# Recurrence step: where the state's diagonal is built, how its spread through the TensorEngine is divided, and how the vector engine's first product consumes it

A Trainium2 kernel in raw Bass, reviewed for correctness before it was run.

## The reference

~~~python
import numpy as np
import jax
import jax.numpy as jnp
def _softmax(x, axis=-1):
    return jax.nn.softmax(x, axis=axis)
def _gelu(x):
    return jax.nn.gelu(x, approximate=True)
def _silu(x):
    return jax.nn.silu(x)
def _sigmoid(x):
    return jax.nn.sigmoid(x)
def _layernorm(x, axis=-1, eps=1e-05):
    m = jnp.mean(x, axis=axis, keepdims=True)
    v = jnp.var(x, axis=axis, keepdims=True)
    return (x - m) / jnp.sqrt(v + eps)
def _scatter_add(tgt, idx, src, axis=0):
    return tgt.at[idx].add(src)
def _segment_sum(src, seg, n):
    return jax.ops.segment_sum(src, seg, n)
kernel_name = 'mk_adaln_ffn_d1_seqx_r4_ef16b6'
def setup_inputs(seed: int=0):
    np.random.seed(seed)
    _w = jnp.asarray
    def _rec_inputs():
        import jax
        import jax.numpy as jnp
        _rk = jax.random.key(seed)
        x = -7.109e-05 + 0.9999 * jax.random.normal(jax.random.fold_in(_rk, 1), (2, 1024, 256), jnp.float32)
        _lenS = 1024 - jax.random.randint(jax.random.fold_in(_rk, 7), (2,), 0, max(1, 1024 // 4) + 1, jnp.int32)
        _lenS2 = 1024 - jax.random.randint(jax.random.fold_in(_rk, 8), (2,), 0, max(1, 1024 // 4) + 1, jnp.int32)
        cond_1024 = -0.00356592 + 0.997978 * jax.random.normal(jax.random.fold_in(_rk, 11), (2, 256), jnp.float32)
        return (x, cond_1024)
    x, cond_1024 = _rec_inputs()
    def _L0_cond_setup():
        import jax, jax.numpy as jnp
        import numpy as np
        import math
        N, T, D, H = (128, 128, 256, 256)
        key = jax.random.key(seed)
        k1, k2, k3, k4 = jax.random.split(key, 4)
        x = jax.random.normal(k1, (N, T, D), dtype=jnp.float32)
        h0 = jax.random.normal(k2, (N, H), dtype=jnp.float32)
        Wx = jax.random.normal(k3, (D, H), dtype=jnp.float32) / math.sqrt(D)
        Wh = jax.random.normal(k4, (H, H), dtype=jnp.float32) / math.sqrt(H)
        b = jnp.zeros((H,), dtype=jnp.float32)
        return {'x': x, 'h0': h0, 'Wx': Wx, 'Wh': Wh, 'b': b}
    _L0_cond_all = _L0_cond_setup()
    _L0_cond_in = {k: v for k, v in _L0_cond_all.items() if k in ('Wx', 'Wh', 'b')}
    del _L0_cond_all
    def _L0_ffn_setup():
        import jax, jax.numpy as jnp
        import numpy as np
        TOP_K = 4
        key = jax.random.key(seed)
        ks = jax.random.split(key, 8)
        B, S, D, I, E = (4, 512, 256, 128, 16)
        scale = 0.05
        return {'x': jax.random.normal(ks[0], (B, S, D), dtype=jnp.float32), 'router_w': jax.random.normal(ks[1], (E, D), dtype=jnp.float32) * scale, 'w1_w': jax.random.normal(ks[2], (E, I, D), dtype=jnp.float32) * scale, 'w1_b': jax.random.normal(ks[3], (E, I), dtype=jnp.float32) * scale, 'w2_w': jax.random.normal(ks[4], (E, D, I), dtype=jnp.float32) * scale, 'w2_b': jax.random.normal(ks[5], (E, D), dtype=jnp.float32) * scale, 'w3_w': jax.random.normal(ks[6], (E, I, D), dtype=jnp.float32) * scale, 'w3_b': jax.random.normal(ks[7], (E, I), dtype=jnp.float32) * scale}
    _L0_ffn_all = _L0_ffn_setup()
    _L0_ffn_in = {k: v for k, v in _L0_ffn_all.items() if k in ('router_w', 'w1_w', 'w1_b', 'w2_w', 'w2_b', 'w3_w', 'w3_b')}
    del _L0_ffn_all
    return {'x': x, 'cond_1024': cond_1024, 'L0_cond_Wx': _L0_cond_in['Wx'], 'L0_cond_Wh': _L0_cond_in['Wh'], 'L0_cond_b': _L0_cond_in['b'], 'L0_ffn_router_w': _L0_ffn_in['router_w'], 'L0_ffn_w1_w': _L0_ffn_in['w1_w'], 'L0_ffn_w1_b': _L0_ffn_in['w1_b'], 'L0_ffn_w2_w': _L0_ffn_in['w2_w'], 'L0_ffn_w2_b': _L0_ffn_in['w2_b'], 'L0_ffn_w3_w': _L0_ffn_in['w3_w'], 'L0_ffn_w3_b': _L0_ffn_in['w3_b']}
def reference(x, cond_1024, L0_cond_Wx, L0_cond_Wh, L0_cond_b, L0_ffn_router_w, L0_ffn_w1_w, L0_ffn_w1_b, L0_ffn_w2_w, L0_ffn_w2_b, L0_ffn_w3_w, L0_ffn_w3_b):
    import jax
    import jax.numpy as jnp
    def _L0_cond_ref(x, h0, Wx, Wh, b):
        import jax, jax.numpy as jnp
        import numpy as np
        import math
        N, T, D, H = (128, 128, 256, 256)
        xw = jnp.einsum('ntd,dh->nth', x, Wx) + b
        def step(h_prev, xw_t):
            h_next = jnp.tanh(xw_t + h_prev @ Wh)
            return (h_next, h_next)
        _, hs = jax.lax.scan(step, h0, jnp.swapaxes(xw, 0, 1))
        return jnp.swapaxes(hs, 0, 1)
    def _L0_ffn_ref(x, router_w, w1_w, w1_b, w2_w, w2_b, w3_w, w3_b):
        import jax, jax.numpy as jnp
        import numpy as np
        TOP_K = 4
        B, S, D = x.shape
        E = router_w.shape[0]
        K = TOP_K
        scores = jax.nn.softmax(jnp.einsum('bsd,ed->bse', x, router_w), axis=-1)
        top_scores, sel = jax.lax.top_k(scores, K)
        sel_flat = sel.reshape(B, S * K)
        ts_flat = top_scores.reshape(B, S * K)
        idxs = jnp.argsort(sel_flat, axis=-1, stable=True)
        ts = jnp.take_along_axis(ts_flat, idxs, axis=-1)
        tok = idxs // K
        xs = jnp.take_along_axis(x, tok[:, :, None], axis=1)
        T = S * K // E
        xs = xs.reshape(B, E, T, D).transpose(1, 0, 2, 3).reshape(E, B * T, D)
        h1 = jnp.einsum('end,eid->eni', xs, w1_w) + w1_b[:, None, :]
        h3 = jnp.einsum('end,eid->eni', xs, w3_w) + w3_b[:, None, :]
        h = jax.nn.silu(h1) * h3
        out = jnp.einsum('eni,edi->end', h, w2_w) + w2_b[:, None, :]
        out = out.reshape(E, B, T, D).transpose(1, 0, 2, 3).reshape(B, S * K, D)
        out = out * ts[:, :, None]
        res = jax.vmap(lambda t, o: jnp.zeros((S, D), x.dtype).at[t].add(o))(tok, out)
        return res
    x = x + _L0_ffn_ref(_L0_cond_ref(x, cond_1024, L0_cond_Wx, L0_cond_Wh, L0_cond_b), L0_ffn_router_w, L0_ffn_w1_w, L0_ffn_w1_b, L0_ffn_w2_w, L0_ffn_w2_b, L0_ffn_w3_w, L0_ffn_w3_b)
    return x
_drawn_inputs = setup_inputs
def setup_inputs(seed=0):
    import zlib
    import numpy as np
    out = dict(_drawn_inputs(seed))
    spreads = {'L0_cond_b': (0.0, 0.533)}
    factors = {'cond_1024': 8.0,
     'L0_cond_Wh': 2.705,
     'L0_ffn_w1_w': 2.677,
     'L0_ffn_w1_b': 8.0,
     'L0_ffn_w2_b': 4.789,
     'L0_ffn_w3_b': 8.0}
    for name, (base, spread) in spreads.items():
        noise = np.random.default_rng([zlib.crc32(name.encode()), seed]).standard_normal(out[name].shape)
        drawn = base * np.exp(spread * noise) if base else spread * noise
        out[name] = jnp.asarray(drawn.astype(out[name].dtype))
    for name, factor in factors.items():
        out[name] = (out[name] * factor).astype(out[name].dtype)
    return out
~~~

## The kernel before

This version passed the check below.

~~~python
from contextlib import ExitStack
import concourse.bass as bass
from concourse import mybir
P = 128
NB, T, D, E, I, K = 2, 1024, 256, 16, 128, 4
DC = D // P
GW = D // 4
BLK = 128
NBLK = T // BLK
BT = BLK * NB
NTOK = NB * T
TILES = NTOK // P
SHARE = T * K // E
SHARE_BITS = SHARE.bit_length() - 1
SMALLEST = 2.0 ** -126
UPPER = -1 << 12
CHAINS = DC * 2 * NB
COLS = DC * NB
NUDGE = 2.0 ** -24 * (1 + 2.0 ** -10)
TANH_NUM = (-2.76076847742355e-16, 2.00018790482477e-13, -8.60467152213735e-11, 5.12229709037114e-08,
            1.48572235717979e-05, 6.37261928875436e-04, 4.89352455891786e-03)
TANH_DEN = (1.19825839466702e-06, 1.18534705686654e-04, 2.26843463243900e-03, 4.89352518554385e-03)
TANH_BOUND = 7.99881172180175781
TANH_SMALL = 0.0004
ROW_LINKS, PRODUCT_LINKS, SUM_LINKS, TANH_LINKS = 37, 5, 22, 8
assert SHARE == 1 << SHARE_BITS
def program(nc, xT, x_tok, h0, WxT, WhT, b, rw, w1, w1_b, w2, w2_b, w3, w3_b, ident, tri, par, iota, out):
    f32, i32, u32 = mybir.dt.float32, mybir.dt.int32, mybir.dt.uint32
    ACT = mybir.ActivationFunctionType
    ALU = mybir.AluOpType
    AX = mybir.AxisListType
    with ExitStack() as ctx:
        def sbuf(name, shape, dt=f32):
            return ctx.enter_context(nc.sbuf_tensor(name, shape, dt))
        def psum(name):
            return ctx.enter_context(nc.psum_tensor(name, [P, 512], f32))
        def sem(name):
            return ctx.enter_context(nc.semaphore(name))
        identity = sbuf("identity", [P, P])
        router = sbuf("router", [P, DC, E])
        up = sbuf("up", [P, E, 2, DC, I])
        up_b = sbuf("up_b", [P, 2, E])
        down = sbuf("down", [P, E, D])
        down_b = sbuf("down_b", [E, D])
        earlier = sbuf("earlier", [P, P])
        same = sbuf("same", [P, P])
        expert_no = sbuf("expert_no", [P, E])
        consts = sbuf("consts", [P, len(TANH_NUM) + len(TANH_DEN) + 1])
        ones = sbuf("ones", [P, P])
        one = sbuf("one", [P, 1])
        states = sbuf("states", [P, DC, NTOK])
        prev = sbuf("prev", [P, DC, BT])
        parts = sbuf("parts", [P, 3, COLS])
        small = sbuf("small", [P, 12, COLS])
        pre, clipped, sq, num, den, inv, neg_den, quot, rem, is_small, kept, rest_of = (small[:, i] for i in range(12))
        silu = sbuf("silu", [P, 2, BT])
        hidden = sbuf("hidden", [P, E, NTOK])
        logits = sbuf("logits", [P, TILES, E])
        probs = sbuf("probs", [P, TILES, E])
        stat = sbuf("stat", [P, 3, TILES])
        top = sbuf("top", [P, TILES, 8])
        top_i = sbuf("top_i", [P, TILES, 8], u32)
        top_f = sbuf("top_f", [P, TILES, 8])
        chosen = sbuf("chosen", [P, E, TILES])
        place = sbuf("place", [P, E, TILES])
        place_i = sbuf("place_i", [P, E, TILES], i32)
        dealt = sbuf("dealt", [P, K, TILES])
        comb = sbuf("comb", [P, TILES, E])
        comb_t = sbuf("comb_t", [P, 2, E])
        flat_hidden = hidden[:].rearrange("p e n -> p (e n)")
        taken = [0]
        def take(size):
            taken[0] += size
            assert taken[0] <= E * NTOK
            return flat_hidden[:, taken[0] - size:taken[0]]
        xw = take(DC * NTOK).rearrange("p (o n) -> p o n", o=DC)
        wx, wx_hi, wx_lo = (take(DC * D).rearrange("p (o k) -> p o k", o=DC) for _ in range(3))
        wh, wh_hi, wh_lo = (take(CHAINS * P).rearrange("p (o m) -> p o m", o=DC) for _ in range(3))
        bias = take(DC)
        first_scratch = taken[0]
        x_row = take(2 * NTOK).rearrange("p (s n) -> p s n", s=2)
        x_hi, x_lo, row_ph, row_pl, row_s, row_e, row_t, row_v = (take(NTOK) for _ in range(8))
        row_bit = take(NTOK).bitcast(i32)
        taken[0] = first_scratch
        diag = take(3 * COLS * P).rearrange("p (a j m) -> p a j m", a=3, j=COLS)
        pair_size = CHAINS * (P + 1) * 2
        sums = [take(pair_size) for _ in range(2)]
        drops = take(CHAINS * P * 2)
        ph, pl, s_, e_, tmp, v_, nothing = (take(CHAINS * P) for _ in range(7))
        bit = take(CHAINS * P).bitcast(i32)
        flat_states = states[:].rearrange("p c n -> p (c n)")
        is_k = flat_states[:, 0:K * E * TILES].rearrange("p (k e t) -> p k e t", k=K, e=E)
        work = flat_states[:, K * E * TILES:2 * K * E * TILES].rearrange("p (k e t) -> p k e t", k=K, e=E)
        comb_T = flat_states[0:E, K * E * TILES:K * E * TILES + 2 * P].rearrange("e (s n) -> e s n", s=2)
        ones_scan = flat_states[:, 2 * K * E * TILES:2 * K * E * TILES + E * TILES]
        up_flat = up[:].rearrange("p e w c i -> p (e w c i)")
        staged = up_flat[:, 0:2 * E * P].rearrange("p (s e n) -> p s e n", s=2, e=E)
        rest = up_flat[:, 2 * E * P:]
        acc = rest[:, 0:4 * D].rearrange("p (s a d) -> p s a d", s=2, a=2)
        x_res = rest[:, 4 * D:6 * D].rearrange("p (s d) -> p s d", s=2)
        result = rest[:, 6 * D:8 * D].rearrange("p (s d) -> p s d", s=2)
        comb_T_all = rest[0:E, 8 * D:8 * D + NTOK]
        spread = [psum("spread0"), psum("spread1"), psum("spread2")]
        h1_ps = [psum("h1_0"), psum("h1_1")]
        h3_ps = [psum("h3_0"), psum("h3_1")]
        lg_ps = psum("lg_ps")
        down_ps = [h1_ps[0], h3_ps[0], h1_ps[1], h3_ps[1]]
        earlier_ps, same_ps = spread[0][:, 0:E * TILES], spread[1][:, 0:E * TILES]
        combT_ps, b2_ps = [*spread, lg_ps], lg_ps[:, 0:D]
        TQ = TILES // len(combT_ps)
        BANKS = len(down_ps)
        PAIRS = E // 2
        rec_loaded, ffn_loaded, row_loaded = sem("rec_loaded"), sem("ffn_loaded"), [sem("row_loaded0"), sem("row_loaded1")]
        row_link, row_added = sem("row_link"), sem("row_added")
        product_link, sum_link, tanh_link, horner_link = sem("product_link"), sem("sum_link"), sem("tanh_link"), sem("horner_link")
        row_bit_ready, row_nudge_ready, bit_ready, nudge_ready = sem("row_bit_ready"), sem("row_nudge_ready"), sem("bit_ready"), sem("nudge_ready")
        guess_ready, g_placed = sem("guess_ready"), sem("g_placed")
        consts_ready, ones_set = sem("consts_ready"), sem("ones_set")
        parts_ready, spread_ready = sem("parts_ready"), sem("spread_ready")
        diag_ready = [sem("diag_ready0"), sem("diag_ready1"), sem("diag_ready2")]
        sq_ready, den_ready, num_ready = sem("sq_ready"), sem("den_ready"), sem("num_ready")
        quot_ready, tanh_ready, prev_ready = sem("quot_ready"), sem("tanh_ready"), sem("prev_ready")
        h1_made, h3_made, silu_made, hidden_made = sem("h1_made"), sem("h3_made"), sem("silu_made"), sem("hidden_made")
        lg_made, lg_copied = sem("lg_made"), sem("lg_copied")
        shifted, exp_made, chosen_ready, counted = sem("shifted"), sem("exp_made"), sem("chosen_ready"), sem("counted")
        dve_step, ones_ready, one_ready = sem("dve_step"), sem("ones_ready"), sem("one_ready")
        tile_staged, comb_staged, combT_made, combT_copied = sem("tile_staged"), sem("comb_staged"), sem("combT_made"), sem("combT_copied")
        b2_made, b2_added, down_made, down_used = sem("b2_made"), sem("b2_added"), sem("down_made"), sem("down_used")
        acc0_step = sem("acc0_step")
        xres_loaded = [sem("xres_loaded0"), sem("xres_loaded1")]
        tile_done, stored = sem("tile_done"), [sem("stored0"), sem("stored1")]
        REC_LOADS, FFN_LOADS = 13, 10
        FREE = 2
        LG_FREE = 1
        def waits(eng, s, value):
            if not isinstance(value, int) or value > 0:
                eng.wait_ge(s, value)
        def is_int(v):
            return isinstance(v, int)
        def tokens(blk):
            return slice(blk * BT, blk * BT + BT) if is_int(blk) else bass.ds(blk * BT, BT)
        block = ctx.enter_context(nc.Block())
        @block.sync
        def _(sp):
            for o in range(DC):
                rows = slice(o * P, o * P + P)
                sp.dma_start(wx[:, o], WxT[rows]).then_inc(rec_loaded, 16)
                for n in range(NB):
                    sp.dma_start(wh[:, o].rearrange("p (c n k) -> p c n k", c=DC, n=NB)[:, :, n],
                                 WhT[rows].rearrange("p (c k) -> p c k", c=DC)).then_inc(rec_loaded, 16)
                sp.dma_start(parts[:, 0, o * NB:o * NB + NB], h0[rows]).then_inc(rec_loaded, 16)
                sp.dma_start(bias[:, o:o + 1], b[rows]).then_inc(rec_loaded, 16)
            sp.dma_start(identity[:], ident).then_inc(rec_loaded, 16)
            sp.dma_start(earlier[:], tri).then_inc(rec_loaded, 16)
            sp.dma_start(same[:], par).then_inc(rec_loaded, 16)
            def load_row(k, slot):
                one_row = slice(k, k + 1) if is_int(k) else bass.ds(k, 1)
                sp.dma_start(x_row[:, slot], xT[one_row, :].to_broadcast([P, NTOK])).then_inc(row_loaded[slot], 16)
            for slot in range(2):
                load_row(slot, slot)
            sp.dma_start(router[:], rw.rearrange("(c p) n -> p c n", p=P)).then_inc(ffn_loaded, 16)
            for w, src in enumerate((w1, w3)):
                for c in range(DC):
                    sp.dma_start(up[:, :, w, c, :], src[c * P:c * P + P].rearrange("p (e i) -> p e i", e=E)).then_inc(ffn_loaded, 16)
            for w, src in enumerate((w1_b, w3_b)):
                sp.dma_start(up_b[:, w, :], src).then_inc(ffn_loaded, 16)
            sp.dma_start(down[:], w2.rearrange("i (e d) -> i e d", e=E)).then_inc(ffn_loaded, 16)
            sp.dma_start(down_b[:], w2_b).then_inc(ffn_loaded, 16)
            sp.dma_start(expert_no[:], iota).then_inc(ffn_loaded, 16)
            with sp.Fori(1, D // 2) as v:
                for slot in range(2):
                    sp.wait_ge(row_added, 2 * v - 1 + slot)
                    load_row(2 * v + slot, slot)
            sp.wait_ge(h3_made, NBLK * E)
            for slot in range(2):
                sp.dma_start(x_res[:, slot], x_tok[slot * P:slot * P + P]).then_inc(xres_loaded[slot], 16)
            def store(tile, slot):
                rows = slice(tile * P, tile * P + P) if is_int(tile) else bass.ds(tile * P, P)
                sp.wait_ge(tile_done, tile + 1)
                sp.dma_start(out[rows], result[:, slot]).then_inc(stored[slot], 16)
            with sp.Fori(0, TILES // 2 - 1) as v:
                for slot in range(2):
                    store(2 * v + slot, slot)
                    sp.wait_ge(stored[slot], 16 * (v + 1))
                    sp.dma_start(x_res[:, slot], x_tok[bass.ds((2 * v + 2 + slot) * P, P)]).then_inc(xres_loaded[slot], 16)
            for slot in range(2):
                store(TILES - 2 + slot, slot)
            for slot in range(2):
                sp.wait_ge(stored[slot], 16 * (TILES // 2))
        @block.tensor
        def _(pe):
            def spread_state(t):
                for a in range(3):
                    pe.wait_ge(diag_ready[a], t + 1)
                    nc.tensor.matmul(spread[a][:, 0:COLS * P], ones[:], diag[:, a].rearrange("p j m -> p (j m)"),
                                     start=True, stop=True).then_inc(spread_ready, 1)
            def up_part(blk, e, part):
                w, half, c = part // (2 * DC), part // DC % 2, part % DC
                cols = slice(half * P, half * P + P)
                ps, used, made = ((h1_ps, silu_made, h1_made), (h3_ps, hidden_made, h3_made))[w]
                if half == 0 and c == 0:
                    waits(pe, used, blk * E + e - 1 + FREE)
                mm = nc.tensor.matmul(ps[e % 2][:, cols], up[:, e, w, c, :], prev[:, c, cols], start=c == 0, stop=c == DC - 1)
                if half == 1 and c == DC - 1:
                    mm.then_inc(made, 1)
            def router_part(blk, j):
                if j == 0:
                    waits(pe, lg_copied, blk + LG_FREE)
                for c in range(DC):
                    mm = nc.tensor.matmul(lg_ps[:, j * E:j * E + E], prev[:, c, j * P:j * P + P], router[:, c, :],
                                          start=c == 0, stop=c == DC - 1)
                if j == 1:
                    mm.then_inc(lg_made, 1)
            pe.wait_ge(ones_set, 1)
            with pe.Fori(0, T) as t:
                spread_state(t)
            pe.wait_ge(ffn_loaded, 16 * FFN_LOADS)
            with pe.Fori(0, NBLK - 1) as blk:
                pe.wait_ge(prev_ready, blk + 1)
                for j in range(2):
                    router_part(blk, j)
                for e in range(E):
                    for part in range(4 * DC):
                        up_part(blk, e, part)
            pe.wait_ge(prev_ready, NBLK)
            for j in range(2):
                router_part(NBLK - 1, j)
            for e in range(E):
                for part in range(4 * DC):
                    up_part(NBLK - 1, e, part)
            pe.wait_ge(chosen_ready, 1)
            flat = chosen[:].rearrange("p e t -> p (e t)")
            nc.tensor.matmul(earlier_ps, earlier[:], flat, start=True, stop=True)
            nc.tensor.matmul(same_ps, same[:], flat, start=True, stop=True).then_inc(counted, 1)
            pe.wait_ge(down_used, BANKS)
            for tile in range(TILES):
                n = tile % TQ * P
                mm = nc.tensor.transpose(combT_ps[tile // TQ][0:E, n:n + P], comb[:, tile, :], identity[:])
                if tile % TQ == TQ - 1:
                    mm.then_inc(combT_made, 1)
            with pe.Fori(0, TILES // 2) as v:
                for slot in range(2):
                    tile = 2 * v + slot
                    pe.wait_ge(tile_staged, tile + 1)
                    for pair in range(PAIRS):
                        bank = down_ps[pair % BANKS]
                        pe.wait_ge(down_used, tile * PAIRS + pair + 1)
                        for q in range(2):
                            mm = nc.tensor.matmul(bank[:, q * D:q * D + D], staged[:, slot, 2 * pair + q, :],
                                                  down[:, 2 * pair + q, :], start=True, stop=True)
                        mm.then_inc(down_made, 1)
                        if pair == BANKS:
                            pe.wait_ge(comb_staged, tile + 1)
                            nc.tensor.matmul(b2_ps, comb_T[:, slot], down_b[:], start=True, stop=True).then_inc(b2_made, 1)
        @block.scalar
        def _(act):
            def silu_of(blk, e):
                waits(act, h1_made, blk * E + e + 1)
                waits(act, hidden_made, blk * E + e - 1 + FREE)
                nc.scalar.activation(silu[:, e % 2], h1_ps[e % 2][:, 0:BT], ACT.Silu, bias=up_b[:, 0, e:e + 1]).then_inc(silu_made, 1)
            def horner(out, coeff):
                for j in range(COLS):
                    ins = nc.scalar.activation(out[:, j:j + 1], sq[:, j:j + 1], ACT.Identity, scale=out[:, j:j + 1], bias=coeff)
                return ins
            NUM, DEN = len(TANH_NUM), len(TANH_DEN)
            def coeff(i):
                return consts[:, i:i + 1]
            act.wait_ge(rec_loaded, 16 * REC_LOADS)
            act.wait_ge(consts_ready, NUM + DEN + 1)
            def nudge_of(out, bit):
                return nc.scalar.activation(out, bit, ACT.Identity, scale=-NUDGE, bias=coeff(NUM + DEN))
            def place(guess):
                x = guess.rearrange("p (h k two) -> p h k two", h=CHAINS, two=2)
                return nc.scalar.copy(x[:, :, 0:P, 1], x[:, :, 1:, 0])
            with act.Fori(0, D) as k:
                for o in range(DC):
                    act.wait_ge(row_bit_ready, DC * k + o + 1)
                    nudge_of(row_t, row_bit).then_inc(row_nudge_ready, 1)
            with act.Fori(0, T) as t:
                act.wait_ge(parts_ready, t + 1)
                for j in range(COLS):
                    ins = nc.scalar.activation(diag[:, 1, j], identity[:], ACT.Identity, scale=parts[:, 1, j:j + 1])
                ins.then_inc(diag_ready[1], 1)
                for i in range(2):
                    act.wait_ge(guess_ready, 2 * t + i + 1)
                    place(sums[i]).then_inc(g_placed, 1)
                act.wait_ge(bit_ready, t + 1)
                nudge_of(tmp, bit).then_inc(nudge_ready, 1)
                act.wait_ge(sq_ready, t + 1)
                nc.scalar.activation(num, sq, ACT.Identity, scale=TANH_NUM[0], bias=coeff(1))
                nc.scalar.activation(den, sq, ACT.Identity, scale=TANH_DEN[0], bias=coeff(NUM + 1)).then_inc(horner_link, 1)
                act.wait_ge(horner_link, t * (NUM - 1) + 1)
                horner(num, coeff(2))
                horner(den, coeff(NUM + 2)).then_inc(horner_link, 1)
                act.wait_ge(horner_link, t * (NUM - 1) + 2)
                horner(num, coeff(3)).then_inc(horner_link, 1)
                horner(den, coeff(NUM + 3)).then_inc(den_ready, 1)
                for i in range(4, NUM):
                    act.wait_ge(horner_link, t * (NUM - 1) + i - 1)
                    ins = horner(num, coeff(i))
                    ins.then_inc(num_ready if i == NUM - 1 else horner_link, 1)
                act.wait_ge(quot_ready, t + 1)
                for j in range(COLS):
                    ins = nc.scalar.activation(rem[:, j:j + 1], quot[:, j:j + 1], ACT.Identity, scale=neg_den[:, j:j + 1], bias=num[:, j:j + 1])
                ins.then_inc(horner_link, 1)
                act.wait_ge(horner_link, t * (NUM - 1) + NUM - 1)
                for j in range(COLS):
                    ins = nc.scalar.activation(quot[:, j:j + 1], rem[:, j:j + 1], ACT.Identity, scale=inv[:, j:j + 1], bias=quot[:, j:j + 1])
                ins.then_inc(tanh_ready, 1)
            act.wait_ge(ffn_loaded, 16 * FFN_LOADS)
            with act.Fori(0, NBLK - 1) as blk:
                nc.scalar.preload_act_table_set("silu_and_others")
                for e in range(E):
                    silu_of(blk, e)
            for e in range(E):
                silu_of(NBLK - 1, e)
                if e == 1:
                    act.wait_ge(shifted, 1)
                    nc.scalar.activation(probs[:], logits[:], ACT.Exp).then_inc(exp_made, 1)
            def stage_hidden(tile, slot):
                cols = slice(tile * P, tile * P + P) if is_int(tile) else bass.ds(tile * P, P)
                nc.scalar.copy(staged[:, slot], hidden[:, :, cols]).then_inc(tile_staged, 1)
            def stage_comb(tile, slot):
                cols = slice(tile * P, tile * P + P) if is_int(tile) else bass.ds(tile * P, P)
                one_tile = slice(tile, tile + 1) if is_int(tile) else bass.ds(tile, 1)
                nc.scalar.copy(comb_t[:, slot], comb[:, one_tile, :].rearrange("p t e -> p (t e)"))
                nc.scalar.copy(comb_T[:, slot], comb_T_all[:, cols]).then_inc(comb_staged, 1)
            act.wait_ge(h3_made, NBLK * E)
            act.wait_ge(hidden_made, NBLK * E + FREE)
            for slot in range(2):
                stage_hidden(slot, slot)
            for i, bank in enumerate(combT_ps):
                act.wait_ge(combT_made, i + 1)
                nc.scalar.copy(comb_T_all[:, i * TQ * P:(i + 1) * TQ * P], bank[0:E, :]).then_inc(combT_copied, 1)
            act.wait_ge(combT_copied, len(combT_ps))
            for slot in range(2):
                stage_comb(slot, slot)
            with act.Fori(1, TILES // 2) as v:
                for slot in range(2):
                    act.wait_ge(down_made, (2 * v + slot - 1) * PAIRS)
                    stage_hidden(2 * v + slot, slot)
                    act.wait_ge(tile_done, 2 * v + slot - 1)
                    stage_comb(2 * v + slot, slot)
        @block.gpsimd
        def _(pool):
            def copy(dst, src):
                ones = one[:]
                while len(ones.shape) < len(dst.shape):
                    ones = ones.unsqueeze(1)
                return nc.gpsimd.tensor_tensor(out=dst, in0=src, in1=ones.to_broadcast(list(dst.shape)), op=ALU.mult)
            for i, value in enumerate(TANH_NUM + TANH_DEN + (NUDGE,)):
                nc.gpsimd.memset(consts[:, i:i + 1], value).then_inc(consts_ready, 1)
            nc.gpsimd.memset(ones[:], 1.0).then_inc(ones_set, 1)
            nc.gpsimd.memset(one[:], 1.0).then_inc(one_ready, 1)
            pool.wait_ge(one_ready, 1)
            pool.wait_ge(rec_loaded, 16 * REC_LOADS)
            with pool.Fori(0, T) as t:
                pool.wait_ge(parts_ready, t + 1)
                nc.gpsimd.tensor_tensor(out=diag[:, 2], in0=identity[:].unsqueeze(1).to_broadcast([P, COLS, P]),
                                        in1=parts[:, 2].unsqueeze(2).to_broadcast([P, COLS, P]), op=ALU.mult).then_inc(diag_ready[2], 1)
            pool.wait_ge(parts_ready, T + 1)
            copy(prev[:], states[:, :, tokens(0)]).then_inc(prev_ready, 1)
            with pool.Fori(1, NBLK) as blk:
                pool.wait_ge(h3_made, blk * E)
                pool.wait_ge(lg_made, blk)
                copy(prev[:], states[:, :, tokens(blk)]).then_inc(prev_ready, 1)
            pool.wait_ge(prev_ready, NBLK)
            nc.gpsimd.memset(ones_scan, 1.0).then_inc(ones_ready, 1)
        @block.vector
        def _(dve):
            done = [0]
            def link(ins):
                done[0] += 1
                ins.then_inc(dve_step, 1)
                dve.wait_ge(dve_step, done[0])
            def links(semaphore, first):
                count = [0]
                def linked(ins):
                    count[0] += 1
                    ins.then_inc(semaphore, 1)
                    dve.wait_ge(semaphore, first + count[0])
                return linked, count
            def tt(out, a, c, op):
                return nc.vector.tensor_tensor(out=out, in0=a, in1=c, op=op)
            def stt(out, a, scalar, c, op0, op1):
                return nc.vector.scalar_tensor_tensor(out=out, in0=a, scalar=scalar, in1=c, op0=op0, op1=op1)
            def halves(hi, lo, x, linked):
                linked(nc.vector.tensor_single_scalar(out=hi.bitcast(i32), in_=x.bitcast(i32), scalar=UPPER, op=ALU.bitwise_and))
                return tt(lo, x, hi, ALU.subtract)
            def sum_error(e, a, ph, s, t, linked):
                linked(tt(e, s, a, ALU.subtract))
                linked(tt(t, s, e, ALU.subtract))
                tt(t, a, t, ALU.subtract)
                linked(tt(e, ph, e, ALU.subtract))
                return tt(e, t, e, ALU.add)
            def add_odd(v, e, pl, t, bit, nudge, linked, out=None):
                linked(tt(v, e, pl, ALU.add))
                bit_made = nc.vector.tensor_single_scalar(out=bit, in_=v.bitcast(i32), scalar=1, op=ALU.bitwise_and)
                nudged = nudge(bit_made)
                linked(tt(e, v, e, ALU.subtract))
                linked(tt(e, pl, e, ALU.subtract))
                linked(stt(e, e, 2.0 ** 126, v, ALU.mult, ALU.mult))
                nudged()
                linked(stt(e, e, 1.0, t, ALU.min, ALU.mult))
                linked(stt(e, e, -NUDGE, v, ALU.max, ALU.mult))
                return tt(v if out is None else out, v, e, ALU.add)
            def input_row(k, slot):
                linked, count = links(row_link, k * ROW_LINKS)
                col = bass.ds(k, 1)
                x = x_row[:, slot]
                linked(halves(x_hi, x_lo, x, linked))
                for o in range(DC):
                    w, hi, lo = wx[:, o, col], wx_hi[:, o, col], wx_lo[:, o, col]
                    linked(nc.vector.tensor_scalar(out=row_ph, in0=x, scalar1=w, scalar2=None, op0=ALU.mult))
                    linked(stt(row_pl, x_hi, hi, row_ph, ALU.mult, ALU.subtract))
                    linked(stt(row_pl, x_hi, lo, row_pl, ALU.mult, ALU.add))
                    linked(stt(row_pl, x_lo, hi, row_pl, ALU.mult, ALU.add))
                    linked(stt(row_pl, x_lo, lo, row_pl, ALU.mult, ALU.add))
                    linked(tt(row_s, xw[:, o], row_ph, ALU.add))
                    linked(sum_error(row_e, xw[:, o], row_ph, row_s, row_t, linked))
                    def nudge(bit_made):
                        bit_made.then_inc(row_bit_ready, 1)
                        return lambda: dve.wait_ge(row_nudge_ready, DC * k + o + 1)
                    linked(add_odd(row_v, row_e, row_pl, row_t, row_bit, nudge, linked))
                    last = tt(xw[:, o], row_s, row_v, ALU.add)
                    if o < DC - 1:
                        linked(last)
                last.then_inc(row_added, 1)
                dve.wait_ge(row_added, k + 1)
                assert count[0] == ROW_LINKS, count
            def by_chain(x):
                return x.rearrange("p (h k) -> p h k", h=CHAINS)
            def pairs(x):
                return x.rearrange("p (h k two) -> p h k two", h=CHAINS, two=2)
            def step(t):
                tt(diag[:, 0], identity[:].unsqueeze(1).to_broadcast([P, COLS, P]),
                   parts[:, 0].unsqueeze(2).to_broadcast([P, COLS, P]), ALU.mult).then_inc(diag_ready[0], 1)
                linked, count = links(product_link, t * PRODUCT_LINKS)
                shape = [P, DC, COLS * P]
                h, h_hi, h_lo = (spread[a][:, 0:COLS * P].unsqueeze(1).to_broadcast(shape) for a in range(3))
                by_o = [x.rearrange("p (o m) -> p o m", o=DC) for x in (ph, pl, s_, e_, tmp)]
                dve.wait_ge(spread_ready, 3 * t + 1)
                tt(by_o[0], h, wh, ALU.mult)
                dve.wait_ge(spread_ready, 3 * t + 2)
                tt(by_o[1], h_hi, wh_hi, ALU.mult)
                linked(tt(by_o[2], h_hi, wh_lo, ALU.mult))
                linked(tt(pl, pl, ph, ALU.subtract))
                dve.wait_ge(spread_ready, 3 * t + 3)
                tt(by_o[3], h_lo, wh_hi, ALU.mult)
                linked(tt(pl, pl, s_, ALU.add))
                tt(by_o[4], h_lo, wh_lo, ALU.mult)
                linked(tt(pl, pl, e_, ALU.add))
                linked(tt(pl, pl, tmp, ALU.add))
                for i in range(CHAINS):
                    ins = nc.vector.tensor_tensor_scan(out=pairs(sums[0])[:, i, 1:, 0], data0=by_chain(ph)[:, i], data1=by_chain(nothing)[:, i],
                                                       initial=0.0, op0=ALU.add, op1=ALU.add)
                ins.then_inc(guess_ready, 1)
                dve.wait_ge(guess_ready, 2 * t + 1)
                assert count[0] == PRODUCT_LINKS, count
                linked, count = links(sum_link, t * SUM_LINKS)
                ph_, pl_, s, e, t_, v, bits = (by_chain(x) for x in (ph, pl, s_, e_, tmp, v_, bit))
                def corrected(guess, better, lo):
                    for j in range(CHAINS):
                        at = j * (P + 1) * 2
                        ins = nc.vector.tensor_tensor_scan(out=better[:, at + 1:at + 1 + 2 * P], data0=guess[:, at:at + 2 * P],
                                                           data1=drops[:, j * 2 * P:(j + 1) * 2 * P], initial=0.0,
                                                           op0=ALU.subtract, op1=ALU.subtract)
                    return ins
                lo = pairs(drops)[:, :, :, 0]
                a, g = pairs(sums[0])[:, :, 0:P, 0], pairs(sums[0])[:, :, 1:, 0]
                linked(sum_error(e, a, ph_, g, t_, linked))
                linked(tt(lo, e, pl_, ALU.add))
                dve.wait_ge(g_placed, 2 * t + 1)
                corrected(sums[0], sums[1], lo).then_inc(guess_ready, 1)
                dve.wait_ge(guess_ready, 2 * t + 2)
                a, g = pairs(sums[1])[:, :, 0:P, 0], pairs(sums[1])[:, :, 1:, 0]
                linked(tt(s, a, ph_, ALU.add))
                linked(sum_error(e, a, ph_, s, t_, linked))
                linked(tt(s, s, g, ALU.subtract))
                linked(tt(e, s, e, ALU.add))
                def nudge(bit_made):
                    bit_made.then_inc(bit_ready, 1)
                    return lambda: dve.wait_ge(nudge_ready, t + 1)
                linked(add_odd(v, e, pl_, t_, bits, nudge, linked, out=lo))
                dve.wait_ge(g_placed, 2 * t + 2)
                linked(corrected(sums[1], sums[0], lo))
                halves_of = pairs(sums[0])[:, :, P, 0].rearrange("p (o c n) -> p o c n", o=DC, c=DC)
                now = bass.ds(t * NB, NB)
                by_batch = [x.rearrange("p (o n) -> p o n", o=DC) for x in (pre, parts[:, 0])]
                linked(tt(by_batch[0], halves_of[:, :, 0], halves_of[:, :, 1], ALU.add))
                linked(tt(by_batch[0], xw[:, :, now], by_batch[0], ALU.add))
                assert count[0] == SUM_LINKS, count
                linked, count = links(tanh_link, t * TANH_LINKS)
                linked(nc.vector.tensor_scalar(out=clipped, in0=pre, scalar1=TANH_BOUND, scalar2=-TANH_BOUND, op0=ALU.min, op1=ALU.max))
                tt(sq, clipped, clipped, ALU.mult).then_inc(sq_ready, 1)
                linked(nc.vector.tensor_single_scalar(out=is_small, in_=clipped, scalar=-TANH_SMALL, op=ALU.is_gt))
                linked(stt(is_small, clipped, TANH_SMALL, is_small, ALU.is_lt, ALU.mult))
                tt(kept, is_small, clipped, ALU.mult)
                nc.vector.tensor_scalar(out=rest_of, in0=is_small, scalar1=-1.0, scalar2=1.0, op0=ALU.mult, op1=ALU.add)
                dve.wait_ge(den_ready, t + 1)
                nc.vector.reciprocal(out=inv, in_=den)
                nc.vector.tensor_scalar(out=neg_den, in0=den, scalar1=-1.0, scalar2=None, op0=ALU.mult)
                dve.wait_ge(num_ready, t + 1)
                linked(tt(num, num, clipped, ALU.mult))
                tt(quot, num, inv, ALU.mult).then_inc(quot_ready, 1)
                dve.wait_ge(tanh_ready, t + 1)
                linked(tt(quot, quot, rest_of, ALU.mult))
                linked(tt(parts[:, 0], quot, kept, ALU.add))
                linked(nc.vector.tensor_copy(states[:, :, now], by_batch[1]))
                halves(parts[:, 1], parts[:, 2], parts[:, 0], linked).then_inc(parts_ready, 1)
                dve.wait_ge(parts_ready, t + 2)
                assert count[0] == TANH_LINKS, count
            def hidden_of(blk, e):
                dve.wait_ge(h3_made, blk * E + e + 1)
                dve.wait_ge(silu_made, blk * E + e + 1 + FREE)
                nc.vector.scalar_tensor_tensor(out=hidden[:, e, tokens(blk)], in0=h3_ps[e % 2][:, 0:BT], scalar=up_b[:, 1, e:e + 1],
                                               in1=silu[:, e % 2], op0=ALU.add, op1=ALU.mult).then_inc(hidden_made, 1)
            def copy_logits(blk):
                dve.wait_ge(lg_made, blk + 1)
                tiles = slice(2 * blk, 2 * blk + 2) if is_int(blk) else bass.ds(2 * blk, 2)
                nc.vector.tensor_copy(logits[:, tiles, :], lg_ps[:, 0:2 * E].rearrange("p (t e) -> p t e", t=2)).then_inc(lg_copied, 1)
            nc.vector.memset(h1_ps[0][:, 0:1], 0.0).then_inc(silu_made, FREE)
            nc.vector.memset(h3_ps[0][:, 0:1], 0.0).then_inc(hidden_made, FREE)
            nc.vector.memset(lg_ps[:, 0:1], 0.0).then_inc(lg_copied, LG_FREE)
            link(nc.vector.memset(xw, 0.0))
            dve.wait_ge(rec_loaded, 16 * REC_LOADS)
            link(halves(wx_hi, wx_lo, wx, link))
            link(halves(wh_hi, wh_lo, wh, link))
            with dve.Fori(0, D // 2) as v:
                for slot in range(2):
                    dve.wait_ge(row_loaded[slot], 16 * (v + 1))
                    input_row(2 * v + slot, slot)
            for o in range(DC):
                link(nc.vector.tensor_scalar(out=xw[:, o], in0=xw[:, o], scalar1=bias[:, o:o + 1], scalar2=None, op0=ALU.add))
            for x in sums:
                link(nc.vector.memset(x, 0.0))
            link(nc.vector.memset(drops, 0.0))
            link(nc.vector.memset(nothing, 0.0))
            halves(parts[:, 1], parts[:, 2], parts[:, 0], link).then_inc(parts_ready, 1)
            dve.wait_ge(parts_ready, 1)
            with dve.Fori(0, T) as t:
                step(t)
            dve.wait_ge(ffn_loaded, 16 * FFN_LOADS)
            with dve.Fori(0, NBLK - 1) as blk:
                copy_logits(blk)
                for e in range(E):
                    hidden_of(blk, e)
            LAST = NBLK - 1
            def over_e(x):
                return x.unsqueeze(2).to_broadcast([P, TILES, E])
            copy_logits(LAST)
            dve.wait_ge(lg_copied, NBLK + LG_FREE)
            link(nc.vector.tensor_reduce(out=stat[:, 0], in_=logits[:], axis=AX.X, op=ALU.max))
            nc.vector.tensor_tensor(out=logits[:], in0=logits[:], in1=over_e(stat[:, 0]), op=ALU.subtract).then_inc(shifted, 1)
            for e in range(3):
                hidden_of(LAST, e)
            dve.wait_ge(exp_made, 1)
            link(nc.vector.tensor_reduce(out=stat[:, 1], in_=probs[:], axis=AX.X, op=ALU.add))
            link(nc.vector.reciprocal(out=stat[:, 2], in_=stat[:, 1]))
            link(nc.vector.tensor_tensor(out=probs[:], in0=probs[:], in1=over_e(stat[:, 2]), op=ALU.mult))
            link(nc.vector.scalar_tensor_tensor(out=probs[:], in0=probs[:], scalar=SMALLEST, in1=probs[:], op0=ALU.is_ge, op1=ALU.mult))
            hidden_of(LAST, 3)
            for half in range(2):
                for t in range(half * TILES // 2, (half + 1) * TILES // 2):
                    last = nc.vector.max(out=top[:, t], in_=probs[:, t])
                link(last)
                hidden_of(LAST, 4 + 2 * half)
                for t in range(half * TILES // 2, (half + 1) * TILES // 2):
                    last = nc.vector.max_index(out=top_i[:, t], in_max=top[:, t], in_values=probs[:, t])
                link(last)
                hidden_of(LAST, 5 + 2 * half)
            link(nc.vector.tensor_copy(top_f[:], top_i[:]))
            shape = [P, K, E, TILES]
            def per_slot(x):
                return x.unsqueeze(2).to_broadcast(shape)
            def slots(x):
                return x[:, :, 0:K].rearrange("p t k -> p k t")
            experts = expert_no[:].unsqueeze(1).unsqueeze(3).to_broadcast(shape)
            dve.wait_ge(ones_ready, 1)
            link(nc.vector.tensor_tensor(out=is_k, in0=experts, in1=per_slot(slots(top_f)), op=ALU.is_equal))
            nc.vector.tensor_reduce(out=chosen[:], in_=is_k.rearrange("p k e t -> p e t k"), axis=AX.X, op=ALU.add).then_inc(chosen_ready, 1)
            for e in range(8, E):
                hidden_of(LAST, e)
            dve.wait_ge(counted, 1)
            dve.wait_ge(ones_ready, 1)
            flat = place[:].rearrange("p e t -> p (e t)")
            link(nc.vector.tensor_tensor_scan(out=flat, data0=ones_scan, data1=same_ps, initial=0.0, op0=ALU.mult, op1=ALU.add))
            link(nc.vector.tensor_tensor(out=flat, in0=flat, in1=same_ps, op=ALU.subtract))
            link(nc.vector.tensor_tensor(out=flat, in0=flat, in1=earlier_ps, op=ALU.add))
            link(nc.vector.tensor_copy(place_i[:], place[:]))
            link(nc.vector.tensor_single_scalar(out=place_i[:], in_=place_i[:], scalar=SHARE_BITS, op=ALU.arith_shift_right))
            link(nc.vector.tensor_copy(place[:], place_i[:]))
            link(nc.vector.tensor_tensor(out=work, in0=is_k, in1=place[:].unsqueeze(1).to_broadcast(shape), op=ALU.mult))
            link(nc.vector.tensor_reduce(out=dealt[:], in_=work.rearrange("p k e t -> p k t e"), axis=AX.X, op=ALU.add))
            link(nc.vector.tensor_tensor(out=work, in0=experts, in1=per_slot(dealt[:]), op=ALU.is_equal))
            link(nc.vector.tensor_tensor(out=work, in0=work, in1=per_slot(slots(top)), op=ALU.mult))
            nc.vector.tensor_reduce(out=comb[:], in_=work.rearrange("p k e t -> p t e k"), axis=AX.X, op=ALU.add).then_inc(down_used, BANKS)
            with dve.Fori(0, TILES // 2) as v:
                for slot in range(2):
                    tile = 2 * v + slot
                    dve.wait_ge(comb_staged, tile + 1)
                    for pair in range(PAIRS):
                        n = tile * PAIRS + pair
                        bank = down_ps[pair % BANKS]
                        a, c = acc[:, slot], comb_t[:, slot]
                        e = 2 * pair
                        dve.wait_ge(down_made, n + 1)
                        if pair == 0:
                            dve.wait_ge(xres_loaded[slot], 16 * (v + 1))
                            nc.vector.scalar_tensor_tensor(out=a[:, 0], in0=bank[:, 0:D], scalar=c[:, e:e + 1], in1=x_res[:, slot],
                                                           op0=ALU.mult, op1=ALU.add).then_inc(acc0_step, 1)
                            nc.vector.tensor_scalar(out=a[:, 1], in0=bank[:, D:2 * D], scalar1=c[:, e + 1:e + 2], scalar2=None,
                                                    op0=ALU.mult).then_inc(down_used, 1)
                        else:
                            dve.wait_ge(acc0_step, n)
                            nc.vector.scalar_tensor_tensor(out=a[:, 0], in0=bank[:, 0:D], scalar=c[:, e:e + 1], in1=a[:, 0],
                                                           op0=ALU.mult, op1=ALU.add).then_inc(acc0_step, 1)
                            dve.wait_ge(down_used, BANKS + n)
                            nc.vector.scalar_tensor_tensor(out=a[:, 1], in0=bank[:, D:2 * D], scalar=c[:, e + 1:e + 2], in1=a[:, 1],
                                                           op0=ALU.mult, op1=ALU.add).then_inc(down_used, 1)
                    dve.wait_ge(b2_made, tile + 1)
                    dve.wait_ge(acc0_step, (tile + 1) * PAIRS)
                    nc.vector.tensor_tensor(out=a[:, 0], in0=a[:, 0], in1=b2_ps, op=ALU.add).then_inc(b2_added, 1)
                    dve.wait_ge(down_used, BANKS + (tile + 1) * PAIRS)
                    dve.wait_ge(b2_added, tile + 1)
                    nc.vector.tensor_tensor(out=result[:, slot], in0=a[:, 0], in1=a[:, 1], op=ALU.add).then_inc(tile_done, 1)
def kernel(x, cond_1024, L0_cond_Wx, L0_cond_Wh, L0_cond_b, L0_ffn_router_w, L0_ffn_w1_w, L0_ffn_w1_b,
           L0_ffn_w2_w, L0_ffn_w2_b, L0_ffn_w3_w, L0_ffn_w3_b):
    import numpy as np
    import concourse.bacc as bacc
    from concourse.bass_utils import run_bass_kernel_spmd
    def first_layer(w):
        return w.transpose(2, 0, 1).reshape(D, E * I)
    p = np.arange(P)
    same = (p[:, None] - p[None]) % NB == 0
    arrays = {
        "xT": x.transpose(2, 1, 0).reshape(D, NTOK),
        "x_tok": x.transpose(1, 0, 2).reshape(NTOK, D),
        "h0": cond_1024.T,
        "WxT": L0_cond_Wx.T,
        "WhT": L0_cond_Wh.T,
        "b": L0_cond_b[:, None],
        "rw": L0_ffn_router_w.T,
        "w1": first_layer(L0_ffn_w1_w),
        "w1_b": L0_ffn_w1_b.T,
        "w2": L0_ffn_w2_w.transpose(2, 0, 1).reshape(I, E * D),
        "w2_b": L0_ffn_w2_b,
        "w3": first_layer(L0_ffn_w3_w),
        "w3_b": L0_ffn_w3_b.T,
        "ident": np.eye(P, dtype=np.float32),
        "tri": (same & (p[:, None] < p[None])).astype(np.float32),
        "par": same.astype(np.float32),
        "iota": np.tile(np.arange(E, dtype=np.float32), (P, 1)),
    }
    arrays = {k: np.ascontiguousarray(v) for k, v in arrays.items()}
    nc = bacc.Bacc("TRN2", target_bir_lowering=False, num_devices=1)
    ins = [nc.dram_tensor(k, v.shape, mybir.dt.float32, kind="ExternalInput").ap() for k, v in arrays.items()]
    out = nc.dram_tensor("out", (NTOK, D), mybir.dt.float32, kind="ExternalOutput").ap()
    program(nc, *ins, out)
    r = run_bass_kernel_spmd(nc, [arrays], core_ids=[0])
    return np.ascontiguousarray(r.results[0]["out"].reshape(T, NB, D).transpose(1, 0, 2))
~~~

## The change

The change shortens the serial path of each recurrence step. The diagonal of the new state is built as soon as `parts[:, 0]` exists, at the end of the previous step, so the TensorEngine can start spreading it while the vector engine stores the state and splits it into high and low parts. The full-precision spread is issued as two 256-column matmuls, each with its own `spread_ready` tick. The vector engine can then multiply the first half by `wh` while the second half is still being produced, and one link is dropped from the tanh chain because nothing later in the step reads `states`.

~~~diff
--- before.py
+++ after.py
@@ -21,9 +21,9 @@
             1.48572235717979e-05, 6.37261928875436e-04, 4.89352455891786e-03)
 TANH_DEN = (1.19825839466702e-06, 1.18534705686654e-04, 2.26843463243900e-03, 4.89352518554385e-03)
 TANH_BOUND = 7.99881172180175781
 TANH_SMALL = 0.0004
-ROW_LINKS, PRODUCT_LINKS, SUM_LINKS, TANH_LINKS = 37, 5, 22, 8
+ROW_LINKS, PRODUCT_LINKS, SUM_LINKS, TANH_LINKS = 37, 5, 22, 7
 assert SHARE == 1 << SHARE_BITS
 def program(nc, xT, x_tok, h0, WxT, WhT, b, rw, w1, w1_b, w2, w2_b, w3, w3_b, ident, tri, par, iota, out):
     f32, i32, u32 = mybir.dt.float32, mybir.dt.int32, mybir.dt.uint32
     ACT = mybir.ActivationFunctionType
@@ -191,10 +191,13 @@
         def _(pe):
             def spread_state(t):
                 for a in range(3):
                     pe.wait_ge(diag_ready[a], t + 1)
-                    nc.tensor.matmul(spread[a][:, 0:COLS * P], ones[:], diag[:, a].rearrange("p j m -> p (j m)"),
-                                     start=True, stop=True).then_inc(spread_ready, 1)
+                    width = NB * P if a == 0 else COLS * P
+                    for first in range(0, COLS * P, width):
+                        cols = slice(first, first + width)
+                        nc.tensor.matmul(spread[a][:, cols], ones[:], diag[:, a].rearrange("p j m -> p (j m)")[:, cols],
+                                         start=True, stop=True).then_inc(spread_ready, 1)
             def up_part(blk, e, part):
                 w, half, c = part // (2 * DC), part // DC % 2, part % DC
                 cols = slice(half * P, half * P + P)
                 ps, used, made = ((h1_ps, silu_made, h1_made), (h3_ps, hidden_made, h3_made))[w]
@@ -431,22 +434,25 @@
             def by_chain(x):
                 return x.rearrange("p (h k) -> p h k", h=CHAINS)
             def pairs(x):
                 return x.rearrange("p (h k two) -> p h k two", h=CHAINS, two=2)
-            def step(t):
+            def diagonal():
                 tt(diag[:, 0], identity[:].unsqueeze(1).to_broadcast([P, COLS, P]),
                    parts[:, 0].unsqueeze(2).to_broadcast([P, COLS, P]), ALU.mult).then_inc(diag_ready[0], 1)
+            def step(t):
                 linked, count = links(product_link, t * PRODUCT_LINKS)
                 shape = [P, DC, COLS * P]
                 h, h_hi, h_lo = (spread[a][:, 0:COLS * P].unsqueeze(1).to_broadcast(shape) for a in range(3))
                 by_o = [x.rearrange("p (o m) -> p o m", o=DC) for x in (ph, pl, s_, e_, tmp)]
-                dve.wait_ge(spread_ready, 3 * t + 1)
-                tt(by_o[0], h, wh, ALU.mult)
-                dve.wait_ge(spread_ready, 3 * t + 2)
+                for half in range(2):
+                    dve.wait_ge(spread_ready, 4 * t + 1 + half)
+                    cols = slice(half * NB * P, (half + 1) * NB * P)
+                    tt(by_o[0][:, :, cols], h[:, :, cols], wh[:, :, cols], ALU.mult)
+                dve.wait_ge(spread_ready, 4 * t + 3)
                 tt(by_o[1], h_hi, wh_hi, ALU.mult)
                 linked(tt(by_o[2], h_hi, wh_lo, ALU.mult))
                 linked(tt(pl, pl, ph, ALU.subtract))
-                dve.wait_ge(spread_ready, 3 * t + 3)
+                dve.wait_ge(spread_ready, 4 * t + 4)
                 tt(by_o[3], h_lo, wh_hi, ALU.mult)
                 linked(tt(pl, pl, s_, ALU.add))
                 tt(by_o[4], h_lo, wh_lo, ALU.mult)
                 linked(tt(pl, pl, e_, ALU.add))
@@ -505,9 +511,10 @@
                 tt(quot, num, inv, ALU.mult).then_inc(quot_ready, 1)
                 dve.wait_ge(tanh_ready, t + 1)
                 linked(tt(quot, quot, rest_of, ALU.mult))
                 linked(tt(parts[:, 0], quot, kept, ALU.add))
-                linked(nc.vector.tensor_copy(states[:, :, now], by_batch[1]))
+                diagonal()
+                nc.vector.tensor_copy(states[:, :, now], by_batch[1])
                 halves(parts[:, 1], parts[:, 2], parts[:, 0], linked).then_inc(parts_ready, 1)
                 dve.wait_ge(parts_ready, t + 2)
                 assert count[0] == TANH_LINKS, count
             def hidden_of(blk, e):
@@ -537,8 +544,9 @@
             link(nc.vector.memset(drops, 0.0))
             link(nc.vector.memset(nothing, 0.0))
             halves(parts[:, 1], parts[:, 2], parts[:, 0], link).then_inc(parts_ready, 1)
             dve.wait_ge(parts_ready, 1)
+            diagonal()
             with dve.Fori(0, T) as t:
                 step(t)
             dve.wait_ge(ffn_loaded, 16 * FFN_LOADS)
             with dve.Fori(0, NBLK - 1) as blk:
~~~

## The check

The check is the build for the chip, then a run in the instruction-level simulator with its race detector on. The run must end, and the outputs must be finite and agree with the reference within bounds. The ways it can end:

A. it passes
B. a data race: two accesses to the same memory (SBUF, PSUM or DRAM) that nothing orders, a PSUM bank conflict among them
C. a semaphore race: a wait that different increments can meet, or an increment or clear that is not ordered with a wait and can change what the wait sees
D. deadlock or hang: instructions wait on each other for ever, whether the build finds the cycle, the simulator stops, or the run times out
E. NaN or inf turns up in an output or on the way
F. wrong values: finite, but they differ from the reference by more than the check allows
G. a read of memory that was never written or still holds another tile's data, or an access out of bounds
H. the build refuses the kernel: no space, an operand or instruction that the hardware rules do not allow, or a check of the builder such as low-precision accumulation
I. the chip stops the program with an error

## The review, before the run

**Spread banks, the riskiest area.** `spread[0]` is one PSUM tensor of `[P, 512]` fp32. That is 2 KiB per partition, exactly one bank.

The old code filled it with one matmul, and the vector engine read it only after that matmul's tick. Now `width = NB * P` is 256 and `COLS * P` is 512, so trip t issues two matmuls. They write columns 0:256 and 256:512 of the same bank on all 128 partitions.

The first matmul raises `spread_ready` to 4t+1. The vector engine passes `dve.wait_ge(spread_ready, 4 * t + 1 + half)` with half=0 and runs `tt(by_o[0][:, :, cols], h[:, :, cols], wh[:, :, cols], ALU.mult)`. This reads `spread[0][:, 0:256]`.

The TensorEngine does not wait between the two matmuls. The inner loop over `first` contains no wait, and `diag_ready[0]` was checked before it. The second matmul is therefore writing 256:512 while the vector engine reads 0:256.

The bytes are disjoint, but the bank and all four quadrants are the same. The Trainium skill's PSUM page says such a pair collides even at disjoint columns, and that accesses must be guarded by bank and quadrant. The 4t+2 wait orders only the second product after the second matmul. Nothing orders the first product against the second matmul, in any trip.

Elsewhere the kernel keeps to whole banks. `up_part` ticks only at `half == 1 and c == DC - 1`. The down projection ticks after both `q` halves. `combT_made` ticks once per bank.

**Reuse of spread across trips.** The matmul of trip t+1 waits for `diag_ready[0] >= t + 2`. That tick comes from `diagonal()` late in step t, after every spread read of that step. Banks 1 and 2 wait for ticks that follow `parts_ready` t+2. Safe.

**diag[:, 0].** It is rewritten at the end of step t, after the vector engine waited for 4t+1 and 4t+2, so both reading matmuls have finished. `parts[:, 0]` is linked before `diagonal()` reads it. Safe.

**Extra diagonal.** `diag_ready[0]` reaches T+1 while the TensorEngine consumes T, so the surplus tick is harmless. The last write lands in memory shared with `hidden`. It completes before the `parts_ready` T+1 wait, which precedes `hidden_of`. The first call, before the loop, overlays `x_row` after every row has been loaded and consumed. Safe.

**Counts.**
- `spread_ready` gains 2+1+1 = 4 per trip, and the waits are 4t+1 to 4t+4.
- Tanh links are `clipped`, two for `is_small`, `num`, `quot`, `parts[:, 0]` and one inside `halves`. That makes 7, matching `TANH_LINKS`.
- No wait exceeds its supply. Each of these semaphores has a single incrementing engine.

**Unlinked states copy.** `states` is read by the pool engine only after `parts_ready` T+1. That tick comes from a later vector instruction in the same in-order queue. The old kernel relied on the same property, for instance for `by_o[0]` before the linked op on `ph`. Safe.

**Shapes and values.** `wh` and `by_o[0]` are `[P, 2, 512]`, so both slices are `[P, 2, 256]`. Columns 0:256 hold chunk 0 for both batches, and the arithmetic is unchanged. `start=True` on the second half clears written bits, not data, and neither half accumulates afterwards.

**Least trust:** the two matmuls into `spread[0]` with a vector read released between them. The race detector should report the first product against the second matmul in that bank.

A 9%, B 84%, C 1%, D 1%, E 1%, F 1%, G 1%, H 1%, I 1%

Forecast: B

## The result

The version failed with a data race.

~~~text
PsumBankConflict: PSUM bank conflict (core 0): DVE READ(spread0) and the earlier PE WRITE(spread0) both use PSUM bank 0, partitions 0-31, and nothing orders them: the earlier instruction is PE instruction #2 and engine DVE is only synchronized with PE instructions through #1. Two engines may not access one 2048-byte PSUM bank within the same 32-partition quadrant at the same time, reads included and whether or not their bytes overlap (here partitions 0-127 on PE and 0-127 on DVE): the bank is one single-ported RAM per partition and the hardware does not arbitrate. On trn2 the NEFF runs to completion and NRT reports TRAINIUM_NC_ERROR_TYPE_PSUM_COLLISION (NRT_EXEC_COMPLETED_WITH_ERR, code 1004), a colliding read can return corrupted data and a colliding Activation or DVE write is mostly dropped; measured for every pairing of a PE write, an Activation read or write and a DVE read or write in one block, clean across quadrants and across banks. Order the two with a semaphore wait, or put them on different banks. (neuron-cc's scheduler fences such pairs, in a pass concourse does not run; Tile serializes the accesses to each PSUM bank.)
Prior Instruction I-174 :  PE Matmult out=[dt.float32@spread0_set+256:[[512, 128], [1, 256]]] in=[dt.float32@hidden_set+8962:[[32768, 128], [1, 256]], dt.float32@ones_set:[[128, 128], [1, 128]]] start_tensor_calc=True stop_tensor_calc=True tile_size=(128, 128) tile_position=(0, 0)  update:S[spread_ready]++1
Current Instruction I-1521 : DVE TensorTensor wait:S[spread_ready]>=R[DVE_tmp_1518] out=[dt.float32@hidden_set+16418:[[32768, 128], [512, 2], [1, 256]]] in=[dt.float32@spread0_set:[[512, 128], [0, 2], [1, 256]], dt.float32@hidden_set+5632:[[32768, 128], [512, 2], [1, 256]]] op=AluOpType.mult 
~~~

## The repair

A later version passed the same check. Against the failing version:

~~~diff
--- before.py
+++ after.py
@@ -105,6 +105,7 @@
         h3_ps = [psum("h3_0"), psum("h3_1")]
         lg_ps = psum("lg_ps")
         down_ps = [h1_ps[0], h3_ps[0], h1_ps[1], h3_ps[1]]
+        spread_h = [spread[0], h1_ps[0]]
         earlier_ps, same_ps = spread[0][:, 0:E * TILES], spread[1][:, 0:E * TILES]
         combT_ps, b2_ps = [*spread, lg_ps], lg_ps[:, 0:D]
         TQ = TILES // len(combT_ps)
@@ -190,13 +191,14 @@
         @block.tensor
         def _(pe):
             def spread_state(t):
-                for a in range(3):
+                pe.wait_ge(diag_ready[0], t + 1)
+                for bank, columns in zip(spread_h, (slice(0, NB), slice(NB, COLS))):
+                    nc.tensor.matmul(bank[:, 0:NB * P], ones[:], diag[:, 0, columns].rearrange("p j m -> p (j m)"),
+                                     start=True, stop=True).then_inc(spread_ready, 1)
+                for a in range(1, 3):
                     pe.wait_ge(diag_ready[a], t + 1)
-                    width = NB * P if a == 0 else COLS * P
-                    for first in range(0, COLS * P, width):
-                        cols = slice(first, first + width)
-                        nc.tensor.matmul(spread[a][:, cols], ones[:], diag[:, a].rearrange("p j m -> p (j m)")[:, cols],
-                                         start=True, stop=True).then_inc(spread_ready, 1)
+                    nc.tensor.matmul(spread[a][:, 0:COLS * P], ones[:], diag[:, a].rearrange("p j m -> p (j m)"),
+                                     start=True, stop=True).then_inc(spread_ready, 1)
             def up_part(blk, e, part):
                 w, half, c = part // (2 * DC), part // DC % 2, part % DC
                 cols = slice(half * P, half * P + P)
@@ -441,12 +443,13 @@
             def step(t):
                 linked, count = links(product_link, t * PRODUCT_LINKS)
                 shape = [P, DC, COLS * P]
-                h, h_hi, h_lo = (spread[a][:, 0:COLS * P].unsqueeze(1).to_broadcast(shape) for a in range(3))
+                h_hi, h_lo = (spread[a][:, 0:COLS * P].unsqueeze(1).to_broadcast(shape) for a in range(1, 3))
                 by_o = [x.rearrange("p (o m) -> p o m", o=DC) for x in (ph, pl, s_, e_, tmp)]
                 for half in range(2):
                     dve.wait_ge(spread_ready, 4 * t + 1 + half)
                     cols = slice(half * NB * P, (half + 1) * NB * P)
-                    tt(by_o[0][:, :, cols], h[:, :, cols], wh[:, :, cols], ALU.mult)
+                    h = spread_h[half][:, 0:NB * P].unsqueeze(1).to_broadcast([P, DC, NB * P])
+                    tt(by_o[0][:, :, cols], h, wh[:, :, cols], ALU.mult)
                 dve.wait_ge(spread_ready, 4 * t + 3)
                 tt(by_o[1], h_hi, wh_hi, ALU.mult)
                 linked(tt(by_o[2], h_hi, wh_lo, ALU.mult))
~~~

## Which parts matter

Each of these was run through the same check:

- only the part of the repair at lines 108 to 108 (from `earlier_ps, same_ps = spread[0][:, 0:E * TILES], spread[1][:, 0:E * TI`) of the failing version: failed with a data race, as before
- the repair without its part at lines 193 to 199 (from `for a in range(3):`) of the failing version: read memory that it had not written, or went out of bounds ("RuntimeError: Attempt to read data for psum tensor h1_0 (id: 4) accessed memory that's partially uninitialized")
- the repair without its part at lines 444 to 444 (from `h, h_hi, h_lo = (spread[a][:, 0:COLS * P].unsqueeze(1).to_broadcast(sh`) of the failing version: passed the check

## Why

**The fault.** It lies in how the new matmul loop and the new product loop meet over one PSUM bank.

On the TensorEngine, `width = NB * P if a == 0 else COLS * P` gives 256 for a = 0. The inner loop therefore issues two matmuls into `spread[0][:, cols]`, and each ends in `.then_inc(spread_ready, 1)`. There is no wait between them.

`spread[0]` is `[P, 512]` fp32, which is 2048 bytes per partition. Both halves sit in one bank.

On the vector engine, trip t with half=0 executes `dve.wait_ge(spread_ready, 4 * t + 1 + half)`. The first matmul's tick alone satisfies it. The engine then runs `tt(by_o[0][:, :, cols], h[:, :, cols], wh[:, :, cols], ALU.mult)`, reading columns 0:256. The second matmul, into columns 256:512, may be in flight, because nothing the vector engine has waited on covers it.

**The tool's message.** Each operand in it can be placed.

- The prior instruction writes `spread0_set+256`, the second half.
- Its moving operand is `hidden_set+8962`. The sizes taken before `diag` are 4096 (xw), 1536 (the three wx parts), 3072 (the three wh parts) and 2 (bias). That puts `diag` at 8706, and its second half starts 256 later.
- The current instruction reads `spread0_set` with no offset and writes `hidden_set+16418`, which is the start of `ph`. It is the half=0 product.
- "only synchronized with PE instructions through #1" is the first matmul's tick, and "#2" is the second matmul.

The bytes are disjoint. The bank and the partitions are the same, and the message says that is enough.

**The repair.** It defines `spread_h = [spread[0], h1_ps[0]]`. The TensorEngine writes the second half to `bank[:, 0:NB * P]` of `h1_ps[0]`, and the vector engine reads each half from `spread_h[half]`. The early product and the second matmul now use different banks.

This cures the fault rather than hiding it, and it keeps the overlap. The bank is free during the recurrence, since `up_part` first writes `h1_ps[0]` after the T loop. Its next use within the recurrence waits for `diag_ready[0]` at t + 2, which the vector engine raises after its reads of trip t.

**The parts.**

- The `spread_h` line alone fails with the data race as before, since nothing uses the name.
- Without the TensorEngine part, the vector engine reads an `h1_0` that the spread never filled. Before that point only `h1_ps[0][:, 0:1]` has been memset, hence "partially uninitialized". That variant also still puts both halves in `spread[0]`. The run does not show whether the bank conflict would be reported as well.
- Without the edit to the line `h, h_hi, h_lo = ...`, the check passes. That edit is tidying, because `h` is assigned again inside the loop.
- The line that gives `h` its new bank was not removed on its own. By the code it is needed: with the other edits in place `h` would be undefined, and with the old definition of `h` and its old use `h[:, :, cols]` kept, the half=1 product would read `spread[0][:, 256:512]`, which the new matmuls do not write in any trip. Not run.

The moved `diagonal()`, the unlinked `states` copy and `TANH_LINKS` = 7 stand unchanged in the passing version, so none of them is by itself what the check reported.

Making the half=0 product wait for 4t+2 should also order the pair, at the cost of the overlap. Not run.

## On a chip

The fault would do harm on a chip wherever the two accesses overlap in time. The Trainium skill's PSUM page reports that a TensorE write and a VectorE read on one bank and quadrant raise `PSUM_COLLISION`, disjoint columns included, with status 1004, and that colliding readers mostly get wrong data. Nothing in the code prevents the overlap, since the second matmul follows the first with no wait between them, but no chip run of this kernel is shown.

## The review in hindsight

The review was right, and it named the pair the tool reported: the first product against the second matmul in `spread[0]`.

Two steps decided it. It sized the tensor, finding that `[P, 512]` fp32 is exactly one bank, so splitting the columns did not split the bank. It then looked for a wait between the two matmuls, found that "The inner loop over `first` contains no wait", and concluded that the 4t+1 tick covers the first matmul only.

It also did not accept disjoint bytes as a reason for safety.

Among the places it closed as safe were the reuse of `diag[:, 0]`, the surplus diagonal tick, the seven tanh links and the unlinked `states` copy. All of them stand unchanged in the version that passed. The runs show no real flaw in the review.

## What to carry to other kernels

When a producer's single write to a PSUM tensor is split so that a consumer can start early, check whether the pieces share a 2 KiB bank and the same 32-partition quadrants. Disjoint columns do not make the accesses independent. For each early wait, list every access to that bank by another engine, reads included, that the awaited tick does not cover. To keep the overlap, put the pieces in different banks, check what else uses the added bank and how that use is ordered, and change writer and reader together: here, changing the reader without the writer ended in a read of uninitialised PSUM.
